# A change to a kernel

A Trainium2 kernel in raw Bass. Each change is traced through the code before it is run; then its result is given, and at the end why.

## The inputs

From the reference program:

~~~python
kernel_name = 'mk_adj_preln_d2_adj_64_abb032'
_drawn_inputs = setup_inputs
def setup_inputs(seed: int = 0):
    np.random.seed(seed)
    _w = jnp.asarray
    def _rec_inputs():
        import jax
        import jax.numpy as jnp
        _gk = jax.random.key(seed)
        x = -0.006082 + 1.001 * jax.random.normal(jax.random.fold_in(_gk, 1), (8192, 64), jnp.float32)
        _a = jax.random.bernoulli(jax.random.fold_in(_gk, 2), 0.000976562, (8192, 8192))
        _a = jnp.logical_or(_a, jnp.swapaxes(_a, -1, -2))
        _a = jnp.logical_or(_a, jnp.eye(8192, dtype=bool))
        adj = _a.astype(jnp.int32)
        return x, adj
    x, adj = _rec_inputs()
    def _L0_gnn_setup():
        import jax, jax.numpy as jnp
        import numpy as np
        ALPHA = 0.2
        NEG_INF = -9000000000000000.0
        key = jax.random.key(seed)
        k1, k2, k3, k4 = jax.random.split(key, 4)
        N, F_IN, F_OUT = (1024, 64, 64)
        h = jax.random.normal(k1, (N, F_IN), dtype=jnp.float32)
        adj = jax.random.randint(k2, (N, N), 0, 2, dtype=jnp.int32)
        lim_W = 1.414 * np.sqrt(6.0 / (F_IN + F_OUT))
        W = jax.random.uniform(k3, (F_IN, F_OUT), minval=-lim_W, maxval=lim_W, dtype=jnp.float32)
        lim_a = 1.414 * np.sqrt(6.0 / (2 * F_OUT + 1))
        a = jax.random.uniform(k4, (2 * F_OUT, 1), minval=-lim_a, maxval=lim_a, dtype=jnp.float32)
        return {'h': h, 'adj': adj, 'W': W, 'a': a}
    _L0_gnn_all = _L0_gnn_setup()
    _L0_gnn_in = {k: v for k, v in _L0_gnn_all.items() if k in ('W', 'a', )}
    del _L0_gnn_all
    def _L1_gnn_setup():
        import jax, jax.numpy as jnp
        import numpy as np
        N = 8192
        F_IN = 64
        F_OUT = 64
        ALPHA = 0.2
        NEG_INF = -9000000000000000.0
        key = jax.random.key(seed)
        k1, k2, k3, k4 = jax.random.split(key, 4)
        h = jax.random.normal(k1, (N, F_IN), dtype=jnp.float32)
        adj = jax.random.randint(k2, (N, N), 0, 2, dtype=jnp.int32)
        W = jax.random.normal(k3, (F_OUT, F_IN), dtype=jnp.float32) * (1.0 / np.sqrt(F_IN))
        a = jax.random.normal(k4, (2 * F_OUT,), dtype=jnp.float32) * (1.0 / np.sqrt(2 * F_OUT))
        return {'h': h, 'adj': adj, 'W': W, 'a': a}
    _L1_gnn_all = _L1_gnn_setup()
    _L1_gnn_in = {k: v for k, v in _L1_gnn_all.items() if k in ('W', 'a', )}
    del _L1_gnn_all
    return {
        "x": x,
        "adj": adj,
        "L0_gnn_W": _L0_gnn_in["W"],
        "L0_gnn_a": _L0_gnn_in["a"],
        "L1_gnn_W": _L1_gnn_in["W"],
        "L1_gnn_a": _L1_gnn_in["a"],
    }
def setup_inputs(seed=0):
    import zlib
    import numpy as np
    out = dict(_drawn_inputs(seed))
    spreads = {}
    factors = {}
    for name, (base, spread) in spreads.items():
        noise = np.random.default_rng([zlib.crc32(name.encode()), seed]).standard_normal(out[name].shape)
        drawn = base * np.exp(spread * noise) if base else spread * noise
        out[name] = jnp.asarray(drawn.astype(out[name].dtype))
    for name, factor in factors.items():
        out[name] = (out[name] * factor).astype(out[name].dtype)
    return out
~~~

## The kernel

This version passes the check below. Parts that the changes do not touch are left out, as marked.

~~~python
from contextlib import ExitStack
import numpy as np
import concourse.bass as bass
from concourse import mybir
ALU = mybir.AluOpType
ACT = mybir.ActivationFunctionType
AX = mybir.AxisListType
F32 = mybir.dt.float32
BF16 = mybir.dt.bfloat16
FP16 = mybir.dt.float16
FP8 = mybir.dt.float8e4
I32 = mybir.dt.int32
U16 = mybir.dt.uint16
U8 = mybir.dt.uint8
P = 128
# ... lines 16 to 18 left out
MARK = 0x40
MARKS = 0x4040
STEEP = 1e20
ONE8 = 0x38
# ... lines 23 to 26 left out
def gat2_kernel(nc, x, adj, w0, a0, w1, a1, out):
    N, F = x.shape
    TILES = N // P
# ... lines 30 to 75 stand in the diff
        def sem(name):
            return ctx.enter_context(nc.semaphore(name))
        x1 = nc.dram_tensor("x1_scratch", (N, F), F32)
        s_dram = nc.dram_tensor("s_scratch", (2, N), F32)
        d_dram = nc.dram_tensor("d_scratch", (2, N), F32)
        y_general = nc.dram_tensor("y_general", (2, N, F), F32)
        psum = ctx.enter_context(nc.psum_tensor("psum", [P, 8, 512], F32))
# ... lines 83 to 106 stand in the diff
        wrow = sb("wrow", [F, 2, F], F32)
# ... lines 108 to 111 left out
        mean = sb("mean", [P, TILES], F32)
# ... lines 113 to 124 stand in the diff
        beyond = sb("beyond", [P, 2], F32)
# ... lines 126 to 133 stand in the diff
        wh = work_f[:, 0:TILES * F].rearrange("p (t f) -> p t f", t=TILES)
        o = TILES * F
# ... lines 136 to 138 left out
        spare = natural.rearrange("p s w -> p (s w)").bitcast(F32).rearrange("p (t f) -> p t f", f=F)
        square = ([work_f[:, q * QT * F:(q + 1) * QT * F].rearrange("p (t f) -> p t f", t=QT) for q in range(4)],
                  [spare[:, (q % 2) * QT:(q % 2 + 1) * QT, :] for q in range(4)])
# ... lines 142 to 147 stand in the diff
        vhigh = work_f[:, TILES * F:2 * TILES * F].rearrange("p (c j) -> p c j", j=LW)
        scores = [vlow[:, c, :] if c < LC // 2 else vhigh[:, c - LC // 2, :] for c in range(LC)]
        nat = natural.rearrange("p s w -> p (s w)")
# ... lines 151 to 156 left out
        d_turned = small[0:TILES, P:2 * P]
        chunk_max = small[:, 2 * P:2 * P + LC]
# ... lines 159 to 166 stand in the diff
        waug_twice = sem("waug_twice")
# ... lines 168 to 192 left out
        seed_ready = sem("seed_ready")
# ... lines 194 to 200 stand in the diff
        row_in = sem("row_in")
        sign_ready = sem("sign_ready")
        signs_dve = sem("signs_dve")
        chunk_used = sem("chunk_used")
        unpacked = sem("unpacked")
        anded = sem("anded")
        masks_ready = sem("masks_ready")
        bank_done = sem("bank_done")
        bank_free = sem("bank_free")
        sums_free = sem("sums_free")
        neg_ready = sem("neg_ready")
        tanh_ready = sem("tanh_ready")
        finish_step = sem("finish_step")
        y_ready = sem("y_ready")
        xt_in = sem("xt_in")
        y_stored = sem("y_stored")
        def pair(name):
            return [sem(f"{name}_{l}") for l in range(2)]
# ... lines 219 to 230 left out
        gen_neg = pair("gen_neg")
        gen_tanh = pair("gen_tanh")
# ... lines 233 to 241 left out
        def settled(eng):
            eng.sem_inc(apart, 1)
# ... lines 244 to 248 left out
        def _(sp):
# ... lines 250 to 254 left out
            def load_x(L, q0, q1):
                src = src_of[L].rearrange("(t p) f -> p t f", p=P)
                for q in range(q0, q1):
                    sp.dma_start(xall[L][:, q * QT:(q + 1) * QT, :], src[:, q * QT:(q + 1) * QT, :]).then_inc(x_in[q], 16)
            def store_s(L):
                sp.wait_ge(s_copied, L + 1)
                sp.dma_start(s_dram[L].rearrange("(t p) -> t p", p=P), s_turned).then_inc(s_stored, 16)
# ... lines 262 to 277 stand in the diff
                sp.wait_ge(gen_d_stored[L], 16)
                with sp.Fori(0, TILES) as r:
# ... lines 280 to 290 left out
                    sp.dma_start(y_general[L].rearrange("(t p) f -> t p f", p=P)[bass.ds(r, 1)]
                                 .rearrange("t p f -> (t p) f"), y_gen).then_inc(gen_y_stored[L], 16)
                    sp.wait_ge(gen_y_stored[L], (r + 1) * 16)
                    settled(sp)
            def replace(L, q0, q1, nth):
                rows = slice(q0 * QT * P, q1 * QT * P)
# ... lines 297 to 306 stand in the diff
            store_s(0)
# ... lines 308 to 310 left out
            for k in range(1, GT):
                load_adj(GT + k, (GT + k) * STEPS)
            with sp.Fori(2, GROUPS) as g:
# ... lines 314 to 323 stand in the diff
            sp.wait_ge(y_stored, 16 * GROUPS)
            when_unsafe(sp, 0, lambda: replace(0, EARLY, 4, 2))
            load_x(1, EARLY, 4)
            store_s(1)
# ... lines 328 to 338 stand in the diff
            act.sem_inc(stored, 2)
            act.sem_inc(bank_free, GT)
            def store_words(g, k):
                r = g * GT + k
                act.wait_ge(packed, (r + 1) * STEPS + NAT)
                settled(act)
                nc.scalar.copy(words[:, :, bass.ds(r * WPT, WPT)],
                               psum[:, 4 + k % 2, 0:TILES * WPT].rearrange("p (t w) -> p t w", t=TILES)
                               ).then_inc(stored, 1)
# ... lines 348 to 380 left out
            def general(L):
                act.wait_ge(gen_d_turn[L], 1)
                nc.scalar.copy(d_turned, psum[0:TILES, TURN[L] + 1, 0:P]).then_inc(gen_d_copied[L], 1)
                with act.Fori(0, TILES) as r:
                    for c in range(LC):
                        act.wait_ge(gen_scores[L], r * LC + (c + 1))
                        settled(act)
                        nc.scalar.activation(scores[c], scores[c], ACT.Exp, bias=minus_max).then_inc(gen_probs[L], 1)
                    for c in range(LC):
# ... lines 390 to 392 left out
                        nc.scalar.copy(probs_t, psum[:, 0:2, :].rearrange("p b (t i) -> p (b t) i", i=P)
# ... lines 394 to 440 stand in the diff
            prepare(0)
            when_unsafe(act, 0, lambda: general(0))
            group(0, 0, ALL, True)
            with act.Fori(1, GROUPS - 2) as g:
# ... lines 445 to 451 stand in the diff
            normalise(1, 1)
            rectify(1, EARLY * QB, GROUPS)
# ... lines 454 to 463 stand in the diff
            pool.wait_ge(const_pool, 1)
# ... lines 465 to 491 stand in the diff
            dve.sem_inc(sums_free, 1)
            links = [0]
            def link(ins):
                links[0] += 1
                ins.then_inc(chain, 1)
                dve.wait_ge(chain, links[0])
            def constants():
# ... lines 499 to 502 left out
                nc.vector.memset(seed_w[:, :], 0.0).then_inc(const_dve, 1)
# ... lines 504 to 517 left out
                nc.vector.tensor_copy(waug[0:F, :, 0, F:F + 2], psum[0:F, 1, 0:4].rearrange("p (l k) -> p l k", l=2))
# ... lines 519 to 527 stand in the diff
                def spread_of(q):
                    t = slice(q * QT, (q + 1) * QT)
                    dve.wait_ge(squared, 4 * L + q + 1)
                    nc.vector.tensor_reduce(var[:, t], square[L][q], AX.X, ALU.add).then_inc(var_sums, 1)
                    if L == 1:
                        dve.sem_inc(squares_used, 1)
                for q in range(q0, q1):
# ... lines 535 to 538 left out
                    nc.vector.tensor_tensor(xall[L][:, t, :], xall[L][:, t, :],
                                            mean[:, t].unsqueeze(2).to_broadcast((P, QT, F)),
                                            ALU.add).then_inc(centred, 1)
# ... lines 542 to 546 left out
                nc.vector.tensor_scalar(var[:, t], var[:, t], 1.0 / F, EPS, ALU.mult, ALU.add).then_inc(var_ready, 1)
# ... lines 548 to 633 left out
            def plant(L):
                done = [0]
                def step(ins):
# ... lines 637 to 643 left out
                for part in range(3):
# ... lines 645 to 647 left out
                    if part:
                        ins = nc.vector.scalar_tensor_tensor(seed_sum[:, :], seed_part[:, :], ident[:, part:part + 1],
                                                             seed_sum[:, :], ALU.mult, ALU.add)
                    else:
# ... lines 652 to 658 stand in the diff
                dve.sem_inc(gen_masked[L], 1)
                with dve.Fori(0, TILES) as r:
                    done = [0]
                    def link(ins):
                        done[0] += 1
                        ins.then_inc(gen_step[L], 1)
                        dve.wait_ge(gen_step[L], r * GEN_STEPS + done[0])
                    for c in range(LC):
# ... lines 667 to 671 left out
                        dve.sem_inc(gen_masked[L], 1)
# ... lines 673 to 679 left out
                    for c in range(LC):
# ... lines 681 to 683 left out
                        dve.sem_inc(gen_scores[L], 1)
# ... lines 685 to 688 left out
                    link(nc.vector.tensor_reduce(row_sum, chunk_sum, AX.X, ALU.add))
# ... lines 690 to 714 stand in the diff
                        b_out[:, :, :, b, :], w, abs(up), MARKS,
# ... lines 716 to 804 stand in the diff
            constants()
# ... lines 806 to 824 left out
            take_wh(1, EARLY)
# ... lines 826 to 835 stand in the diff
            pe.sem_inc(chunk_used, TOG)
# ... lines 837 to 847 left out
                pe.wait_ge(waug_twice, 16)
# ... lines 849 to 855 stand in the diff
                for j in range(LT):
                    t = (s % STEPS) * LT + j
                    ins = nc.tensor.matmul(psum[:, 4 + k % 2, t * WPT:(t + 1) * WPT],
                                           natural[:, s % NAT, j * P:(j + 1) * P].bitcast(FP8), pack_w[:, :],
                                           start=True, stop=True)
                ins.then_inc(packed, 1)
# ... lines 862 to 907 left out
            def general(L):
                nc.tensor.transpose(psum[0:TILES, TURN[L] + 1, 0:P], sd[:, :, 1], ident[:, :]).then_inc(gen_d_turn[L], 1)
                pe.sem_inc(gen_mm[L], 1)
                with pe.Fori(0, TILES) as r:
                    for c in range(LC):
# ... lines 913 to 920 left out
                        for k in range(LT):
                            t = c * LT + k
# ... lines 923 to 959 stand in the diff
            for L in range(2):
# ... lines 961 to 965 left out
                pe.wait_ge(seed_ready, L + 1)
                if L == 0:
                    with pe.Fori(0, GROUPS - 2) as g:
                        group(0, g, ALL)
# ... lines 970 to 976 stand in the diff
    import concourse.bacc as _bacc
# ... lines 978 to 989 left out
~~~

## The check

Each version is built for the chip and then run in the instruction-level simulator with its race detector on. The run must end, and the outputs must be finite and agree with the reference within bounds. A version can fail by a data race, a semaphore race, a deadlock, NaN or inf, wrong values, a read of memory that it has not written, or a refusal by the build. The simulator fills memory that was never written with NaN and refuses most reads of bytes that still belong to an earlier tile.

## Change 1, to the kernel above

~~~diff
--- before.py
+++ after.py
@@ -30,46 +30,61 @@
     GT = 4
     GROUP = GT * P
     GROUPS = N // GROUP
-    CT = 8
-    CHUNKS = TILES // CT
-    UT = 16
-    UNPACKED = 4
-    UNPACKS = TILES // UT
-    CPU = UT // CT
+    GTS = (4, 8)
+    LGROUPS = tuple(TILES // gt for gt in GTS)
+    CTS = (8, 4)
+    CHUNKS = tuple(TILES // ct for ct in CTS)
+    UTS = (32, 16)
+    UNPACKED = 2
+    CPU = 4
+    BLOCK = CTS[0] * GTS[0] * P
+    LAYER = (0, LGROUPS[0] * CHUNKS[0])
     WPT = P // BITS
     LW = 1024
     LT = LW // P
     STEPS = N // LW
     GSTEPS = GT * STEPS
-    PACE = GSTEPS // CHUNKS
+    PACE = GSTEPS // CHUNKS[0]
     AHEAD = 2 * PACE
     NAT = 8
-    DVE_SIGNS = 2
+    STAGES = 8
+    DVE_SIGNS = (2, 1)
     H = F + 1
     PARTS = 2
-    COLS = (0, 2 * H, 4 * H)
+    PIECE = PARTS * H
+    COLS = (0, PIECE, 2 * PIECE, 3 * PIECE)
     TOP = 2.0 ** 14
     QT = TILES // 4
     QB = QT // GT
     SB = 8
     SPLITS = TILES // SB
     TOG = 4
-    UNSHARED = (GROUPS - 1) * CHUNKS
     EARLY = 3
     SPANS = (((0, 4),), ((0, EARLY), (EARLY, 4)))
     TURN = (0, 4)
     PROJ = (2, 6)
     ALL = 2 * GSTEPS
     FINISH = 6
-    assert GSTEPS == 2 * GROUPS and NAT == 8 and AHEAD == 8
-    assert UNPACKS % UNPACKED == 0 and CHUNKS % TOG == 0
+    assert GSTEPS == 2 * GROUPS and NAT == 8 and AHEAD == 8 and STAGES == 8
+    assert all(c % TOG == 0 and u == CPU * ct and BLOCK == ct * gt * P
+               for c, u, ct, gt in zip(CHUNKS, UTS, CTS, GTS))
     def steps_at(c, limit):
         return [s for s in range(AHEAD + c * PACE, AHEAD + (c + 1) * PACE) if s < limit]
     def words_at(c, limit):
         done = [s + 1 for s in range(AHEAD + (c - 2) * PACE, AHEAD + (c - 1) * PACE) if (s + 1) % STEPS == 0]
         return [d // STEPS - 1 for d in done if d <= limit]
-    def shared(L, g):
-        return L == 1 or isinstance(g, int) and g == GROUPS - 1
+    def shared(L, g, c):
+        return c % 4 != 3 if L == 1 else isinstance(g, int) and g == GROUPS - 1
+    def shared_up_to(L, g, c):
+        if L == 0:
+            return c + 1
+        per_group = sum(shared(1, 0, k) for k in range(CHUNKS[1]))
+        return g * per_group + (CHUNKS[0] + sum(shared(1, 0, k) for k in range(c + 1)))
+    def chunk(L, g, c):
+        return g * CHUNKS[L] + (LAYER[L] + c)
+    def where(L, r, e):
+        q = 2 * r + e if L == 1 else 3 * r + e
+        return q // 3, q % 3
     with ExitStack() as ctx:
         def sb(name, shape, dt):
             return ctx.enter_context(nc.sbuf_tensor(name, shape, dt))
@@ -83,24 +98,25 @@
         words = sb("words", [P, TILES, N // BITS], U16)
         parts = (sb("parts_d", [P, TILES, PARTS, H], FP16),
                  sb("parts_g", [P, TILES, PARTS, H], FP16))
-        work = sb("work", [P, UNPACKED * UT * GROUP], U8)
-        toggle = sb("toggle", [P, TOG * CT * GROUP], U8)
-        stage = sb("stage", [P, 4, LW], I32)
+        work = sb("work", [P, UNPACKED * CPU * BLOCK], U8)
+        toggle = sb("toggle", [P, TOG * BLOCK], U8)
+        stage = sb("stage", [P, STAGES, LW], I32)
         natural = sb("natural", [P, NAT, LW], U8)
-        s_row = sb("s_row", [P, 2, GROUP], F32)
-        sums = sb("sums", [P, GT, 2 * PARTS, H], F32)
-        total = sb("total", [P, GT, H], F32)
-        x_tile = sb("x_tile", [P, GT, F], F32)
-        y_tile = sb("y_tile", [P, GT, F], F32)
-        hneg = sb("hneg", [P, GT, F], F32)
-        th = sb("th", [P, GT, F], F32)
-        ex = sb("ex", [P, GT, F], F32)
-        tmp = sb("tmp", [P, GT, F], F32)
-        rden = sb("rden", [P, GT, 1], F32)
+        s_row0 = sb("s_row", [P, 2, GROUP], F32)
+        sums0 = sb("sums", [P, GT, 2 * PARTS, H], F32)
+        total0 = sb("total", [P, GT, H], F32)
+        x_tile0 = sb("x_tile", [P, GT, F], F32)
+        y_tile0 = sb("y_tile", [P, GT, F], F32)
+        hneg0 = sb("hneg", [P, GT, F], F32)
+        th0 = sb("th", [P, GT, F], F32)
+        ex0 = sb("ex", [P, GT, F], F32)
+        tmp0 = sb("tmp", [P, GT, F], F32)
+        rden0 = sb("rden", [P, GT, 1], F32)
+        rden1 = sb("rden1", [P, GTS[1], 1], F32)
         ident = sb("ident", [P, P], F32)
         pack_w = sb("pack_w", [P, WPT], BF16)
         ones_w = sb("ones_w", [P, P], BF16)
-        seed_w = sb("seed_w", [P, COLS[2]], BF16)
+        seed_w = sb("seed_w", [P, COLS[3]], BF16)
         seed = sb("seed", [P, H], F32)
         seed_part = sb("seed_part", [P, H], BF16)
         seed_sum = sb("seed_sum", [P, H], F32)
@@ -113,12 +129,10 @@
         var = sb("var", [P, TILES], F32)
         std = sb("std", [P, TILES], F32)
         rstd = sb("rstd", [P, TILES], F32)
-        newton = sb("newton", [P, TILES], F32)
         sd = sb("sd", [P, TILES, 2], F32)
         dg = sb("dg", [P, 2, TILES], F32)
         uv = sb("uv", [P, 2, TILES], F32)
         steep_d = sb("steep_d", [P, TILES], F32)
-        zc = sb("zc", [P, 4, TILES], F32)
         tops = sb("tops", [P, 3], F32)
         top = sb("top", [P, 3], F32)
         block_top = sb("block_top", [P, GROUPS], F32)
@@ -126,8 +140,30 @@
         unsafe = sb("unsafe", [P, 2], I32)
         shift = sb("shift", [P, 4], F32)
         minus_d = sb("minus_d", [P, TILES], F32)
-        bits = work.rearrange("p (s j i) -> p s j i", s=UNPACKED, j=UT)
-        tog = toggle.rearrange("p (s j i) -> p s j i", s=TOG, j=CT)
+        bits = [work.rearrange("p (s j i) -> p s j i", s=UNPACKED, j=ut) for ut in UTS]
+        tog = [toggle.rearrange("p (s j i) -> p s j i", s=TOG, j=ct) for ct in CTS]
+        stage_f = stage.rearrange("p s w -> p (s w)").bitcast(F32)
+        big = GTS[1]
+        at = [0]
+        def later(width):
+            at[0] += width
+            assert at[0] <= STAGES * LW
+            return stage_f[:, at[0] - width:at[0]]
+        s_row1 = later(2 * big * P).rearrange("p (s i) -> p s i", s=2)
+        sums1 = later(big * 2 * PARTS * H).rearrange("p (t k h) -> p t k h", t=big, k=2 * PARTS)
+        total1 = later(big * H).rearrange("p (t h) -> p t h", t=big)
+        x_tile1, y_tile1, hneg1, th1, ex1, tmp1 = [later(big * F).rearrange("p (t f) -> p t f", t=big) for _ in range(6)]
+        s_rows = (s_row0, s_row1)
+        sums_of = (sums0, sums1)
+        total_of = (total0, total1)
+        x_tiles = (x_tile0, x_tile1)
+        y_tiles = (y_tile0, y_tile1)
+        hneg_of = (hneg0, hneg1)
+        th_of = (th0, th1)
+        ex_of = (ex0, ex1)
+        tmp_of = (tmp0, tmp1)
+        rden_of = (rden0, rden1)
+        sums = sums0
         xall = (toggle[:, 0:4 * TILES * F].bitcast(F32).rearrange("p (t f) -> p t f", t=TILES),
                 stage.rearrange("p s w -> p (s w)")[:, 0:TILES * F].bitcast(F32).rearrange("p (t f) -> p t f", t=TILES))
         work_f = work[:, :].bitcast(F32)
@@ -142,6 +178,8 @@
         s_turned = sums[0:TILES, :, :, :].rearrange("p a b c -> p (a b c)")[:, 0:P]
         hot = sums[:, :, :, :].rearrange("p a b c -> p (a b c)")[:, 0:P]
         power = sums[:, :, :, :].rearrange("p a b c -> p (a b c)")[:, P:2 * P]
+        newton = sums[:, :, :, :].rearrange("p a b c -> p (a b c)")[:, 7 * P:7 * P + TILES]
+        zc = sums[:, :, :, :].rearrange("p a b c -> p (a b c)")[:, 5 * P:7 * P].rearrange("p (k t) -> p k t", k=4)
         packing_sum = sums[:, :, :, :].rearrange("p a b c -> p (a b c)")[:, 2 * P:2 * P + WPT]
         LC = 8
         vlow = toggle[:, :].bitcast(F32).rearrange("p (c j) -> p c j", j=LW)
@@ -159,8 +197,8 @@
         chunk_sum = small[:, 2 * P + LC:2 * P + 2 * LC]
         col = [small[:, 3 * P + k:3 * P + k + 1] for k in range(6)]
         s_cur, row_max, row_leak, minus_max, row_sum, row_inv = col
-        x_gen = tmp[:, 0, :]
-        y_gen = y_tile[:, 0, :]
+        x_gen = tmp0[:, 0, :]
+        y_gen = y_tile0[:, 0, :]
         const_in = sem("const_in")
         const_pool = sem("const_pool")
         const_dve = sem("const_dve")
@@ -194,7 +232,7 @@
         scaled = [sem("scaled_dve"), sem("scaled_pool")]
         hi_ready = [sem("hi_dve"), sem("hi_pool")]
         parts_ready = [sem("parts_dve"), sem("parts_pool")]
-        stage_in = [sem(f"stage_in{s}") for s in range(4)]
+        stage_in = [sem(f"stage_in{s}") for s in range(STAGES)]
         conv = sem("conv")
         packed = sem("packed")
         stored = sem("stored")
@@ -262,16 +300,18 @@
                 sp.wait_ge(s_stored, 16 * (L + 1))
             def load_adj(row_tile, first_step, steps=range(STEPS)):
                 for s in steps:
-                    slot = s % 4
+                    slot = s % STAGES
                     sp.wait_ge(conv, first_step + (s + 1))
                     sp.dma_start(stage[:, slot, :], adj_t[bass.ds(row_tile, 1), :, s, :].rearrange("r p w -> (r p) w")
                                  ).then_inc(stage_in[slot], 16)
             def load_row(L, g):
-                gg = g + L * GROUPS
+                gg = g + L * LGROUPS[0]
+                rows = GTS[L] * P
                 if not (isinstance(g, int) and g + L == 0):
                     sp.wait_ge(row_in, gg * 16)
-                sp.dma_start(s_row[:, g % 2, :] if isinstance(g, int) else s_row[:, bass.ds(g % 2, 1), :].rearrange("p o i -> p (o i)"),
-                             s_dram[L:L + 1, bass.ds(g * GROUP, GROUP)].to_broadcast((P, GROUP))).then_inc(row_in, 16)
+                into = s_rows[L]
+                sp.dma_start(into[:, g % 2, :] if isinstance(g, int) else into[:, bass.ds(g % 2, 1), :].rearrange("p o i -> p (o i)"),
+                             s_dram[L:L + 1, bass.ds(g * rows, rows)].to_broadcast((P, rows))).then_inc(row_in, 16)
             def general(L):
                 sp.wait_ge(gen_d_copied[L], 1)
                 sp.dma_start(d_dram[L].rearrange("(t p) -> t p", p=P), d_turned).then_inc(gen_d_stored[L], 16)
@@ -297,10 +337,9 @@
                 sp.dma_start(dst_of[L][rows, :], y_general[L][rows, :]).then_inc(gen_fixed[L], 16)
                 sp.wait_ge(gen_fixed[L], 16 * nth)
             load_x(0, 0, 4)
-            load_adj(0, 0, range(4))
+            load_adj(0, 0, range(STEPS))
             sp.wait_ge(const_dve, 4)
             sp.dma_start(waug[F:2 * F, :, 1, :], waug[0:F, :, 0, :]).then_inc(waug_twice, 16)
-            load_adj(0, 0, range(4, STEPS))
             with sp.Fori(1, GT) as r:
                 load_adj(r, r * STEPS)
             load_adj(GT, GSTEPS)
@@ -314,10 +353,10 @@
                 for k in range(GT):
                     load_adj(g * GT + k, (g * GT + k) * STEPS)
                     if k == GT // 2:
-                        sp.wait_ge(masks_ready, (g - 1) * CHUNKS)
+                        sp.wait_ge(masks_ready, (g - 1) * CHUNKS[0])
                         settled(sp)
                         load_row(0, g)
-            sp.wait_ge(conv, GROUPS * GSTEPS + 4)
+            sp.wait_ge(conv, GROUPS * GSTEPS + STAGES)
             sp.wait_ge(y_stored, 16 * EARLY * QB)
             when_unsafe(sp, 0, lambda: replace(0, 0, EARLY, 1))
             load_x(1, 0, EARLY)
@@ -328,11 +367,11 @@
             when_unsafe(sp, 1, lambda: general(1))
             load_row(1, 0)
             load_row(1, 1)
-            with sp.Fori(2, GROUPS) as g:
-                sp.wait_ge(masks_ready, (g + GROUPS - 1) * CHUNKS)
+            with sp.Fori(2, LGROUPS[1]) as g:
+                sp.wait_ge(masks_ready, (g - 1) * CHUNKS[1] + LAYER[1])
                 settled(sp)
                 load_row(1, g)
-            sp.wait_ge(y_stored, 2 * 16 * GROUPS)
+            sp.wait_ge(y_stored, 16 * (LGROUPS[0] + LGROUPS[1]))
             when_unsafe(sp, 1, lambda: replace(1, 0, 4, 1))
         @block.scalar
         def _(act):
@@ -394,47 +433,52 @@
                                        ).then_inc(gen_lhs[L], 1)
                     act.wait_ge(gen_neg[L], r + 1)
                     settled(act)
-                    nc.scalar.activation(th[:, 0, :], hneg[:, 0, :], ACT.Tanh, scale=0.5).then_inc(gen_tanh[L], 1)
+                    nc.scalar.activation(th0[:, 0, :], hneg0[:, 0, :], ACT.Tanh, scale=0.5).then_inc(gen_tanh[L], 1)
                 act.wait_ge(gen_y[L], TILES)
             def signs(L, g, c):
-                n = (g + L * GROUPS) * CHUNKS + c
+                n = chunk(L, g, c)
                 act.wait_ge(chunk_used, n + 1)
-                slot = g % 2
-                row = s_row[:, slot, :] if isinstance(g, int) else s_row[:, bass.ds(slot, 1), :].rearrange("p o i -> p (o i)")
+                row = (s_rows[L][:, g % 2, :] if isinstance(g, int)
+                       else s_rows[L][:, bass.ds(g % 2, 1), :].rearrange("p o i -> p (o i)"))
                 settled(act)
-                for j in range(CT - DVE_SIGNS if shared(L, g) else CT):
-                    t = c * CT + j
-                    ins = nc.scalar.activation(tog[:, c % TOG, j, :], row, ACT.Relu,
+                for j in range(CTS[L] - DVE_SIGNS[L] if shared(L, g, c) else CTS[L]):
+                    t = c * CTS[L] + j
+                    ins = nc.scalar.activation(tog[L][:, c % TOG, j, :], row, ACT.Relu,
                                                scale=STEEP, bias=steep_d[:, t:t + 1])
                 ins.then_inc(sign_ready, 1)
-            def take_sums(L, g):
-                gg = g + L * GROUPS
-                act.wait_ge(sums_free, gg + 1)
-                for r in range(GT):
-                    act.wait_ge(bank_done, gg * GT + r + 1)
+            def take_sums(L, g, r0, r1):
+                if r0 == 0:
+                    act.wait_ge(sums_free, g + (L * LGROUPS[0] + 1))
+                for r in range(r0, r1):
+                    act.wait_ge(bank_done, g * GTS[L] + (L * TILES + r + 1))
                     settled(act)
                     for e in range(2):
-                        ins = nc.scalar.activation(sums[:, r, PARTS * e:PARTS * (e + 1), :].rearrange("p k h -> p (k h)"),
-                                                   psum[:, r, COLS[e]:COLS[e + 1]], ACT.Copy,
-                                                   scale=uv[:, e, bass.ds(g * GT + r, 1)])
+                        bank, third = where(L, r, e)
+                        ins = nc.scalar.activation(sums_of[L][:, r, PARTS * e:PARTS * (e + 1), :].rearrange("p k h -> p (k h)"),
+                                                   psum[:, bank, COLS[third]:COLS[third + 1]], ACT.Copy,
+                                                   scale=uv[:, e, bass.ds(g * GTS[L] + r, 1)])
                     ins.then_inc(bank_free, 1)
             def tanh(L, g):
-                gg = g + L * GROUPS
-                act.wait_ge(neg_ready, gg + 1)
+                act.wait_ge(neg_ready, g + (L * LGROUPS[0] + 1))
                 settled(act)
-                nc.scalar.activation(th[:, :, :], hneg[:, :, :], ACT.Tanh, scale=0.5)
-                nc.scalar.activation(ex[:, :, :], hneg[:, :, :], ACT.Exp).then_inc(tanh_ready, 1)
+                nc.scalar.activation(th_of[L][:, :, :], hneg_of[L][:, :, :], ACT.Tanh, scale=0.5)
+                nc.scalar.activation(ex_of[L][:, :, :], hneg_of[L][:, :, :], ACT.Exp).then_inc(tanh_ready, 1)
             def group(L, g, limit, first):
-                act.wait_ge(row_in, (g + L * GROUPS + 1) * 16)
-                for c in range(CHUNKS):
+                act.wait_ge(row_in, (g + (L * LGROUPS[0] + 1)) * 16)
+                for c in range(CHUNKS[L]):
                     signs(L, g, c)
-                    for k in words_at(c, limit):
-                        store_words(g + 1, k)
+                    if L == 0:
+                        for k in words_at(c, limit):
+                            store_words(g + 1, k)
                     if not first:
-                        if c == 1:
-                            take_sums(L, g - 1)
-                        if c == 5:
-                            tanh(L, g - 1)
+                        if L == 0 and c == 1:
+                            take_sums(0, g - 1, 0, GTS[0])
+                        if L == 0 and c == 5:
+                            tanh(0, g - 1)
+                        if L == 1 and c in (1, 2):
+                            take_sums(1, g - 1, 4 * (c - 1), 4 * c)
+                        if L == 1 and c == 9:
+                            tanh(1, g - 1)
             act.wait_ge(const_dve, 2)
             normalise(0, 0)
             rectify(0, 0, GROUPS)
@@ -445,7 +489,7 @@
                 group(0, g, ALL, False)
             group(0, GROUPS - 2, GSTEPS, False)
             group(0, GROUPS - 1, 0, False)
-            take_sums(0, GROUPS - 1)
+            take_sums(0, GROUPS - 1, 0, GTS[0])
             tanh(0, GROUPS - 1)
             normalise(1, 0)
             rectify(1, 0, EARLY * QB)
@@ -454,10 +498,10 @@
             prepare(1)
             when_unsafe(act, 1, lambda: general(1))
             group(1, 0, 0, True)
-            with act.Fori(1, GROUPS) as g:
+            with act.Fori(1, LGROUPS[1]) as g:
                 group(1, g, 0, False)
-            take_sums(1, GROUPS - 1)
-            tanh(1, GROUPS - 1)
+            take_sums(1, LGROUPS[1] - 1, 0, GTS[1])
+            tanh(1, LGROUPS[1] - 1)
         @block.gpsimd
         def _(pool):
             nc.gpsimd.memset(ident[:, :], 0.0).then_inc(const_pool, 1)
@@ -465,27 +509,28 @@
             nc.gpsimd.affine_select(out=ident[:, :], in_=ident[:, :], compare_op=ALU.not_equal, fill=1.0, base=0,
                                     pattern=[[-1, P]], channel_multiplier=1).then_inc(const_pool, 1)
             def move(L, g):
-                gg = g + L * GROUPS
+                gg = g + L * LGROUPS[0]
+                gt = GTS[L]
                 src = src_of[L].rearrange("(t p) f -> p t f", p=P)
                 dst = dst_of[L].rearrange("(t p) f -> p t f", p=P)
                 if not (isinstance(g, int) and gg == 0):
                     pool.wait_ge(finish_step, gg * FINISH)
                 settled(pool)
-                pool.dma_start(x_tile[:, :, :], src[:, bass.ds(g * GT, GT), :]).then_inc(xt_in, 16)
+                pool.dma_start(x_tiles[L][:, :, :], src[:, bass.ds(g * gt, gt), :]).then_inc(xt_in, 16)
                 pool.wait_ge(y_ready, gg + 1)
                 settled(pool)
-                pool.dma_start(dst[:, bass.ds(g * GT, GT), :], y_tile[:, :, :]).then_inc(y_stored, 16)
+                pool.dma_start(dst[:, bass.ds(g * gt, gt), :], y_tiles[L][:, :, :]).then_inc(y_stored, 16)
                 pool.wait_ge(y_stored, (gg + 1) * 16)
             for L in range(2):
                 pool.wait_ge(dmax_part, L + 1)
                 nc.gpsimd.partition_all_reduce(top[:, :], tops[:, :], P,
                                                bass.bass_isa.ReduceOp.max).then_inc(dmax_ready, 1)
                 move(L, 0)
-                with pool.Fori(1, GROUPS) as g:
+                with pool.Fori(1, LGROUPS[L]) as g:
                     move(L, g)
         @block.vector
         def _(dve):
-            dve.sem_inc(conv, 4)
+            dve.sem_inc(conv, STAGES)
             dve.sem_inc(wh_free, 2)
             dve.sem_inc(parts_ready[0], 2)
             dve.sem_inc(parts_ready[1], 2)
@@ -519,9 +564,9 @@
                 nc.vector.tensor_copy(waug[0:F, 0, 0, 0:F], wrow[:, 0, :])
                 nc.vector.tensor_copy(waug[0:F, 1, 0, 0:F], wcol[:, 1, :]).then_inc(const_dve, 1)
             def convert(eights, s):
-                dve.wait_ge(stage_in[s % 4], (eights * 2 + (s // 4 + 1)) * 16)
+                dve.wait_ge(stage_in[s % STAGES], (eights + (s // STAGES + 1)) * 16)
                 dve.wait_ge(packed, eights * 8 + (s + 1))
-                nc.vector.tensor_scalar(natural[:, s % NAT, :], stage[:, s % 4, :], 0, float(ONE8),
+                nc.vector.tensor_scalar(natural[:, s % NAT, :], stage[:, s % STAGES, :], 0, float(ONE8),
                                         ALU.is_gt, ALU.mult).then_inc(conv, 1)
             def normalise(L, span):
                 q0, q1 = SPANS[L][span]
@@ -652,7 +697,8 @@
                         ins = nc.vector.tensor_scalar(seed_sum[:, :], seed_part[:, :], ident[:, 0:1], None, ALU.mult)
                 step(ins)
                 nc.vector.tensor_copy(seed_w[:, COLS[0]:COLS[0] + H], seed_sum[:, :])
-                nc.vector.tensor_copy(seed_w[:, COLS[1]:COLS[1] + H], seed_sum[:, :]).then_inc(seed_ready, 1)
+                nc.vector.tensor_copy(seed_w[:, COLS[1]:COLS[1] + H], seed_sum[:, :])
+                nc.vector.tensor_copy(seed_w[:, COLS[2]:COLS[2] + H], seed_sum[:, :]).then_inc(seed_ready, 1)
                 nc.vector.memset(seed[:, F:H], SEED)
             GEN_STEPS = 5 * LC + 6 + 3 * LC + 3 + 7
             def general(L):
@@ -690,25 +736,27 @@
                     link(nc.vector.reciprocal(row_inv, row_sum))
                     dve.wait_ge(gen_mm[L], (r + 1) * LC + 1)
                     link(nc.vector.tensor_scalar(y_gen, psum[:, 2, 0:F], row_inv, None, ALU.mult))
-                    nc.vector.tensor_scalar(hneg[:, 0, :], y_gen, 0.0, None, ALU.min).then_inc(gen_neg[L], 1)
+                    nc.vector.tensor_scalar(hneg0[:, 0, :], y_gen, 0.0, None, ALU.min).then_inc(gen_neg[L], 1)
                     dve.wait_ge(gen_tanh[L], r + 1)
-                    link(nc.vector.tensor_scalar(hneg[:, 0, :], th[:, 0, :], -0.5, 0.5, ALU.mult, ALU.add))
-                    link(nc.vector.reciprocal(hneg[:, 0, :], hneg[:, 0, :]))
-                    link(nc.vector.tensor_tensor(hneg[:, 0, :], hneg[:, 0, :], th[:, 0, :], ALU.mult))
+                    link(nc.vector.tensor_scalar(hneg0[:, 0, :], th0[:, 0, :], -0.5, 0.5, ALU.mult, ALU.add))
+                    link(nc.vector.reciprocal(hneg0[:, 0, :], hneg0[:, 0, :]))
+                    link(nc.vector.tensor_tensor(hneg0[:, 0, :], hneg0[:, 0, :], th0[:, 0, :], ALU.mult))
                     link(nc.vector.tensor_scalar(y_gen, y_gen, 0.0, None, ALU.max))
-                    link(nc.vector.tensor_tensor(y_gen, y_gen, hneg[:, 0, :], ALU.add))
+                    link(nc.vector.tensor_tensor(y_gen, y_gen, hneg0[:, 0, :], ALU.add))
                     dve.wait_ge(gen_x_in[L], (r + 1) * 16)
                     link(nc.vector.tensor_tensor(y_gen, y_gen, x_gen, ALU.add))
                     dve.sem_inc(gen_y[L], 1)
                     assert done[0] == GEN_STEPS, done[0]
             def unpack(L, g, u):
-                n = (g + L * GROUPS) * CHUNKS + (u - UNPACKED + 1) * CPU
+                n = chunk(L, g, (u - 1) * CPU)
                 if not (isinstance(g, int) and n <= 0):
                     dve.wait_ge(chunk_used, n + TOG)
-                w = words[:, u * UT:(u + 1) * UT, bass.ds(g * (GT * WPT), GT * WPT)].rearrange(
-                    "p t (k m) -> p t k m", k=GT)
-                b_out = work[:, (u % UNPACKED) * UT * GROUP:(u % UNPACKED + 1) * UT * GROUP].bitcast(U16).rearrange(
-                    "p (t k b m) -> p t k b m", t=UT, k=GT, b=8)
+                gt, ut = GTS[L], UTS[L]
+                half = CPU * BLOCK
+                w = words[:, u * ut:(u + 1) * ut, bass.ds(g * (gt * WPT), gt * WPT)].rearrange(
+                    "p t (k m) -> p t k m", k=gt)
+                b_out = work[:, (u % UNPACKED) * half:(u % UNPACKED + 1) * half].bitcast(U16).rearrange(
+                    "p (t k b m) -> p t k b m", t=ut, k=gt, b=8)
                 for b in range(8):
                     up = 6 - b
                     ins = nc.vector.tensor_scalar(
@@ -716,89 +764,97 @@
                         ALU.logical_shift_left if up >= 0 else ALU.logical_shift_right, ALU.bitwise_and)
                 ins.then_inc(unpacked, 1)
             def own_signs(L, g, c):
-                gg = g + L * GROUPS
-                dve.wait_ge(chunk_used, gg * CHUNKS + c + 1)
-                dve.wait_ge(row_in, (gg + 1) * 16)
-                row = (s_row[:, g % 2, :] if isinstance(g, int)
-                       else s_row[:, bass.ds(g % 2, 1), :].rearrange("p o i -> p (o i)"))
-                for j in range(CT - DVE_SIGNS, CT):
-                    t = c * CT + j
-                    ins = nc.vector.tensor_scalar(tog[:, c % TOG, j, :], row, minus_d[:, t:t + 1], float(MARK),
+                dve.wait_ge(chunk_used, chunk(L, g, c) + 1)
+                dve.wait_ge(row_in, (g + (L * LGROUPS[0] + 1)) * 16)
+                row = (s_rows[L][:, g % 2, :] if isinstance(g, int)
+                       else s_rows[L][:, bass.ds(g % 2, 1), :].rearrange("p o i -> p (o i)"))
+                for j in range(CTS[L] - DVE_SIGNS[L], CTS[L]):
+                    t = c * CTS[L] + j
+                    ins = nc.vector.tensor_scalar(tog[L][:, c % TOG, j, :], row, minus_d[:, t:t + 1], float(MARK),
                                                   ALU.is_gt, ALU.mult)
                 ins.then_inc(signs_dve, 1)
             def masks(L, g, c, between):
-                n = (g + L * GROUPS) * CHUNKS + c
-                edge = bits[:, (c // CPU) % UNPACKED, (c % CPU) * CT:(c % CPU + 1) * CT, :].rearrange(
+                n = chunk(L, g, c)
+                edge = bits[L][:, (c // CPU) % UNPACKED, (c % CPU) * CTS[L]:(c % CPU + 1) * CTS[L], :].rearrange(
                     "p j i -> p (j i)").bitcast(I32)
-                pos = tog[:, c % TOG, :, :].rearrange("p j i -> p (j i)").bitcast(I32)
-                if shared(L, g):
+                pos = tog[L][:, c % TOG, :, :].rearrange("p j i -> p (j i)").bitcast(I32)
+                if shared(L, g, c):
                     if c == 0:
                         own_signs(L, g, 0)
-                    dve.wait_ge(signs_dve, n - UNSHARED + 1)
+                    dve.wait_ge(signs_dve, shared_up_to(L, g, c))
                 between(0)
                 dve.wait_ge(sign_ready, n + 1)
                 if c % CPU == 0:
-                    dve.wait_ge(unpacked, (g + L * GROUPS) * UNPACKS + c // CPU + 1)
+                    dve.wait_ge(unpacked, g * (CHUNKS[L] // CPU) + ((LAYER[L] + c) // CPU + 1))
                 nc.vector.tensor_tensor(pos, edge, pos, ALU.bitwise_and).then_inc(anded, 1)
                 between(1)
-                if shared(L, g) and c + 1 < CHUNKS:
+                if c + 1 < CHUNKS[L] and shared(L, g, c + 1):
                     own_signs(L, g, c + 1)
                 dve.wait_ge(anded, n + 1)
                 nc.vector.tensor_tensor(edge, edge, pos, ALU.bitwise_xor).then_inc(masks_ready, 1)
                 between(2)
             def finish(L, g, step):
-                gg = g + L * GROUPS
+                gg = g + L * LGROUPS[0]
+                gt = GTS[L]
                 before = gg * FINISH
+                parts4, sum1, inv, h, hn = sums_of[L], total_of[L], rden_of[L], tmp_of[L], hneg_of[L]
                 if step == 0:
-                    dve.wait_ge(bank_free, (gg + 1) * GT + GT)
-                    nc.vector.tensor_tensor(sums[:, :, 0:2, :], sums[:, :, 0:2, :], sums[:, :, 2:4, :],
+                    dve.wait_ge(bank_free, g * gt + (L * TILES + gt + GT))
+                    nc.vector.tensor_tensor(parts4[:, :, 0:2, :], parts4[:, :, 0:2, :], parts4[:, :, 2:4, :],
                                             ALU.add).then_inc(finish_step, 1)
                 if step == 1:
                     dve.wait_ge(finish_step, before + 1)
-                    nc.vector.tensor_tensor(total[:, :, :], sums[:, :, 0, :], sums[:, :, 1, :],
+                    nc.vector.tensor_tensor(sum1[:, :, :], parts4[:, :, 0, :], parts4[:, :, 1, :],
                                             ALU.add).then_inc(finish_step, 1)
                 if step == 2:
                     dve.wait_ge(finish_step, before + 2)
                     dve.sem_inc(sums_free, 1)
-                    nc.vector.reciprocal(rden[:, :, :], total[:, :, F:H]).then_inc(finish_step, 1)
+                    nc.vector.reciprocal(inv[:, :, :], sum1[:, :, F:H]).then_inc(finish_step, 1)
                 if step == 3:
                     dve.wait_ge(finish_step, before + 3)
-                    nc.vector.tensor_tensor(tmp[:, :, :], total[:, :, 0:F], rden[:, :, :].to_broadcast((P, GT, F)),
+                    nc.vector.tensor_tensor(h[:, :, :], sum1[:, :, 0:F], inv[:, :, :].to_broadcast((P, gt, F)),
                                             ALU.mult).then_inc(finish_step, 1)
                 if step == 4:
                     dve.wait_ge(finish_step, before + 4)
-                    nc.vector.tensor_scalar(hneg[:, :, :], tmp[:, :, :], 0.0, None, ALU.min).then_inc(neg_ready, 1)
+                    nc.vector.tensor_scalar(hn[:, :, :], h[:, :, :], 0.0, None, ALU.min).then_inc(neg_ready, 1)
                 if step == 5:
                     dve.wait_ge(tanh_ready, gg + 1)
-                    nc.vector.scalar_tensor_tensor(hneg[:, :, :], ex[:, :, :], 1.0, th[:, :, :], ALU.add,
+                    nc.vector.scalar_tensor_tensor(hn[:, :, :], ex_of[L][:, :, :], 1.0, th_of[L][:, :, :], ALU.add,
                                                    ALU.mult).then_inc(finish_step, 1)
                 if step == 6:
                     dve.wait_ge(xt_in, (gg + 1) * 16)
-                    nc.vector.scalar_tensor_tensor(tmp[:, :, :], tmp[:, :, :], 0.0, x_tile[:, :, :], ALU.max,
+                    nc.vector.scalar_tensor_tensor(h[:, :, :], h[:, :, :], 0.0, x_tiles[L][:, :, :], ALU.max,
                                                    ALU.add).then_inc(finish_step, 1)
                 if step == 7:
                     dve.wait_ge(finish_step, before + FINISH)
                     if not (isinstance(g, int) and gg == 0):
                         dve.wait_ge(y_stored, gg * 16)
-                    nc.vector.tensor_tensor(y_tile[:, :, :], hneg[:, :, :], tmp[:, :, :], ALU.add).then_inc(y_ready, 1)
+                    nc.vector.tensor_tensor(y_tiles[L][:, :, :], hn[:, :, :], h[:, :, :], ALU.add).then_inc(y_ready, 1)
             def finish_between(L, g, c, k):
-                if c == 3:
-                    finish(L, g, k)
-                if c == 4 and k < 2:
-                    finish(L, g, 3 + k)
-                if c == 6 and k > 0:
-                    finish(L, g, 4 + k)
-                if c == 7 and k == 0:
-                    finish(L, g, 7)
+                if L == 0:
+                    if c == 3:
+                        finish(0, g, k)
+                    if c == 4 and k < 2:
+                        finish(0, g, 3 + k)
+                    if c == 6 and k > 0:
+                        finish(0, g, 4 + k)
+                    if c == 7 and k == 0:
+                        finish(0, g, 7)
+                elif k == 1:
+                    if 5 <= c < 10:
+                        finish(1, g, c - 5)
+                    if 12 <= c < 15:
+                        finish(1, g, c - 7)
             def group(L, g, limit, first):
                 if L == 0:
                     dve.wait_ge(stored, g * GT + (GT + 2))
-                for c in range(CHUNKS):
+                for c in range(CHUNKS[L]):
                     if c % CPU == 0:
                         unpack(L, g, c // CPU)
                     def between(k):
-                        for s in steps_at(c, limit)[(0, 1, 2)[k]:(1, 2, PACE)[k]]:
-                            convert((g + 1) * (GSTEPS // 8), s)
+                        if L == 0:
+                            for s in steps_at(c, limit)[(0, 1, 2)[k]:(1, 2, PACE)[k]]:
+                                convert((g + 1) * (GSTEPS // 8), s)
                         if not first:
                             finish_between(L, g - 1, c, k)
                     masks(L, g, c, between)
@@ -826,10 +882,10 @@
             prepare(1)
             when_unsafe(dve, 1, lambda: general(1))
             group(1, 0, 0, True)
-            with dve.Fori(1, GROUPS) as g:
+            with dve.Fori(1, LGROUPS[1]) as g:
                 group(1, g, 0, False)
             for step in range(8):
-                finish(1, GROUPS - 1, step)
+                finish(1, LGROUPS[1] - 1, step)
         @block.tensor
         def _(pe):
             pe.sem_inc(packed, NAT)
@@ -849,7 +905,7 @@
             def pack(g, s):
                 step = g * GSTEPS + s
                 k = s // STEPS
-                pe.wait_ge(conv, step + 5)
+                pe.wait_ge(conv, step + (STAGES + 1))
                 if s % STEPS == 0:
                     pe.wait_ge(stored, g * GT + k + 1)
                 settled(pe)
@@ -923,37 +979,51 @@
                             ins = nc.tensor.matmul(psum[:, 2, 0:F], probs_t[:, k, :], wh[:, t, :],
                                                    start=t == 0, stop=t == TILES - 1)
                         ins.then_inc(gen_mm[L], 1)
+            def seed_bank(L, g, r):
+                if L == 0:
+                    pe.wait_ge(bank_free, g * GT + (r + 1))
+                    nc.tensor.matmul(psum[:, r, 0:COLS[2]], ones_w[:, :], seed_w[:, 0:COLS[2]],
+                                     start=True, stop=False, skip_group_check=True)
+                else:
+                    for e in range(2):
+                        bank, third = where(1, r, e)
+                        if third == 0:
+                            top_r = min((3 * bank + 2) // 2, GTS[1] - 1)
+                            pe.wait_ge(bank_free, g * GTS[1] + (TILES + GT - GTS[1] + top_r + 1))
+                            width = COLS[min(3, 2 * GTS[1] - 3 * bank)]
+                            nc.tensor.matmul(psum[:, bank, 0:width], ones_w[:, :], seed_w[:, 0:width],
+                                             start=True, stop=False, skip_group_check=True)
             def group(L, g, limit):
-                gg = g + L * GROUPS
-                for c in range(CHUNKS):
-                    n = gg * CHUNKS + c
-                    for s in steps_at(c, limit)[:2]:
-                        pack(g + 1, s)
+                for c in range(CHUNKS[L]):
+                    n = chunk(L, g, c)
+                    if L == 0:
+                        for s in steps_at(c, limit)[:2]:
+                            pack(g + 1, s)
                     pe.wait_ge(masks_ready, n + 1)
                     settled(pe)
-                    for r in range(GT):
+                    for r in range(GTS[L]):
                         if c == 0:
-                            pe.wait_ge(bank_free, gg * GT + r + 1)
-                            nc.tensor.matmul(psum[:, r, 0:COLS[2]], ones_w[:, :], seed_w[:, :],
-                                             start=True, stop=False, skip_group_check=True)
-                        for j in range(CT):
-                            t = c * CT + j
-                            for e, mask in ((0, tog[:, c % TOG, j, r * P:(r + 1) * P]),
-                                            (1, bits[:, (c // CPU) % UNPACKED, (c % CPU) * CT + j, r * P:(r + 1) * P])):
-                                ins = nc.tensor.matmul(psum[:, r, COLS[e]:COLS[e + 1]], mask.bitcast(FP8),
+                            seed_bank(L, g, r)
+                        for j in range(CTS[L]):
+                            t = c * CTS[L] + j
+                            for e, mask in ((0, tog[L][:, c % TOG, j, r * P:(r + 1) * P]),
+                                            (1, bits[L][:, (c // CPU) % UNPACKED, (c % CPU) * CTS[L] + j, r * P:(r + 1) * P])):
+                                bank, third = where(L, r, e)
+                                ins = nc.tensor.matmul(psum[:, bank, COLS[third]:COLS[third + 1]], mask.bitcast(FP8),
                                                        parts[e][:, t, :, :].rearrange("p k h -> p (k h)"),
-                                                       start=False, stop=(c == CHUNKS - 1 and j == CT - 1),
+                                                       start=False, stop=(c == CHUNKS[L] - 1 and j == CTS[L] - 1),
                                                        skip_group_check=True)
-                        if c == CHUNKS - 1 and r < GT - 1:
+                        if c == CHUNKS[L] - 1 and r < GTS[L] - 1:
                             ins.then_inc(bank_done, 1)
-                    if c == CHUNKS - 1:
+                    if c == CHUNKS[L] - 1:
                         ins.then_inc(chunk_used, 1)
                         pe.wait_ge(chunk_used, n + 1 + TOG)
                         pe.sem_inc(bank_done, 1)
                     else:
                         ins.then_inc(chunk_used, 1)
-                    for s in steps_at(c, limit)[2:]:
-                        pack(g + 1, s)
+                    if L == 0:
+                        for s in steps_at(c, limit)[2:]:
+                            pack(g + 1, s)
             constants()
             prepare(0)
             when_unsafe(pe, 0, lambda: general(0))
@@ -970,7 +1040,7 @@
                     group(0, GROUPS - 2, GSTEPS)
                     group(0, GROUPS - 1, 0)
                 else:
-                    with pe.Fori(0, GROUPS) as g:
+                    with pe.Fori(0, LGROUPS[1]) as g:
                         group(1, g, 0)
 _INS = ["x", "adj", "L0_gnn_W", "L0_gnn_a", "L1_gnn_W", "L1_gnn_a"]
 def kernel(**inputs):
~~~

### Trace

1. The diff in order.
   - Constants: per-layer GTS (4, 8), CTS (8, 4), CHUNKS (8, 16), UTS (32, 16), LGROUPS (16, 8), STAGES 8, COLS with a third region, and helpers `chunk`, `where`, `shared_up_to`.
   - Allocations: `stage` doubled, `seed_w` widened, `rden1` added. The other layer-1 tiles are carved from `stage`, and `newton` and `zc` move into `sums`.
   - Sync: eight `stage_in` semaphores, new `masks_ready` counts.
   - Scalar: `signs`, `take_sums` split by row tile, `tanh`.
   - GpSimd: `move` with 8-tile groups.
   - Vector: `convert`, `unpack`, `own_signs`, `masks`, `finish`.
   - Tensor: `pack`, `seed_bank`, and matmuls into PSUM banks given by `where`.

2. Does the carving fit and stay free of live bytes? s_row1 is 2048 words, sums1 8·4·65 = 2080 (to 4128), total1 520 (to 4648), six tiles of 512 (to 7720), under 8192. `xall[1]` covers words 0..4095. `load_row(1, 0)` follows `store_s(1)` and its `s_stored` wait. The printed layout makes s a product of the projected x, so the reads of `xall[1]` lie before it. x_tile1 starts at word 4648, outside `xall[1]`, and its DMA waits `dmax_part` 2, after all conversions. Closed.

3. `work` is 2·4·4096 = 32768 bytes and was 4·16·512 = 32768. `toggle` stays at 16384. `newton` takes columns 896..959 and `zc` 640..895 of the 1040 in `sums0`, disjoint from `hot`, `power` and `packing_sum`. Could `newton` for layer 1 hit live layer-0 sums? The scalar engine squares for layer 1 only after `tanh(0, GROUPS - 1)`, which needs `neg_ready` from finish step 4, after steps 0 and 1 read the sums. The exact lines using `newton` and defining `small` are left out. Nothing printed conflicts.

4. Stage ring. `conv` starts at 8. Loading step n waits n+1, that is n-7 conversions, so step n-8 has left slot n%8. Step 0 waits 1, step 7 waits 8 (met by the start value), step 511 waits 512. `convert` waits (eights + s//8 + 1)·16: with eights 4 and s = 0 this is 80, the fifth load of slot 0. `pack` waits step+9, matching the start value 8. All agree.

5. Unpacking. Unit u waits `chunk_used >= n + TOG` with n = chunk(L, g, (u-1)·4), so all chunks that read the same half have ended. For L=0, g=1, u=0, n=4: chunks 0..3 complete, and they used half 0. For L=1, g=0, u=0, n=124: chunks through 123 complete. `unpacked` targets: layer 0 gives 2 per group, total 32, and (128+0)//4+1 = 33 for the first of layer 1. Consistent.

6. Shared signs. Layer 0 shares 8 chunks. Layer 1 shares 12 per group. For g=0, c=0 the target is 9; c=2 gives 11; c=4, issued inside `masks` of chunk 3, gives 12. For g=7, c=14 it is 84+8+12 = 104, the total number issued. In layer 1 Scalar writes j 0..2 and Vector j 3 in shared chunks. Layer 1's chunks with c%4 == 3 are written wholly by Scalar. Closed.

7. Row slots. `load_row(1, g)` waits (g-1)·16+128 masks, the end of group g-2. Masks follow both engines' sign reads. `row_in` goes 256, 272 and so on, with each DMA waiting for the former one.

8. Finish order. Layer 1: steps 0..4 at c=5..9, steps 5..7 at c=12..14. `bank_free` target g·8+64+8+4 at g=0 is 76 = 4+64+8. `tanh` comes after signs 9 and neg_ready arrives in masks 9, before tanh_ready is needed at 12. `sums_free` target g+17 is met by step 2 of the preceding group. No cycle.

9. Seeding. `where(1, r, e)` is q=2r+e: bank 0 holds r0e0, r0e1, r1e0; bank 1 holds r1e1, r2e0, r2e1; bank 2 holds r3e0, r3e1, r4e0; bank 5 holds only r7e1. Width is 390 columns for banks 0..4 and COLS[1]=130 for bank 5; one bank has 512. top_r is 1, 2, 4, 5, 7, 7, and the wait g·8+60+top_r+1 means the previous group's top_r was copied out. So one start=True per bank comes after every read of that bank. The Trainium skill's PSUM page says such a start clears written bits over the whole bank; with one seed per bank the three regions then accumulate properly.

10. The reverse direction: can Scalar read a bank that Tensor still writes? In the last chunk the loop runs r=0..7, and "if c == CHUNKS[L] - 1 and r < GTS[L] - 1: ins.then_inc(bank_done, 1)" fires after each r. `take_sums` waits g·8+64+r+1, then reads `psum[:, bank, ...]` for both e. For r=0 it reads bank 0 columns 0..259 as soon as r=0 is done. Tensor goes straight on to r=1, whose e=0 matmuls write bank 0 columns 260..389. Does anything hold either engine? Tensor has no wait between r=0 and r=1 at c=15, as `seed_bank` runs only at c=0. In its loop over r Scalar waits only for `bank_done`; `settled` is Scalar's own increment and orders nothing against Tensor's later work.

11. Does it happen in time? In group g, `take_sums` comes after signs(1), whose `chunk_used` wait n+1 needs only chunk 13 of group g-1, so Scalar can be there while chunk 15 runs. For the last group, `take_sums(1, LGROUPS[1] - 1, 0, GTS[1])` follows the last signs with nothing between, so Scalar sits at the wait when r=0 ends. r=1 is 8 matmuls of 130 columns, four of them to bank 0, while the copy of 260 columns runs some 200 ns or more. Further pairs: r=1 read (banks 0, 1) against r=2 writes (bank 1), and r=3 (bank 2) against r=4. The PSUM page of the Trainium skill states that a Tensor write and a Scalar read in one bank and quadrant collide even at disjoint columns, and asks for guarding by bank.

12. Layer 0 does not have this: q=3r+e puts each r in its own bank r. The layer-1 sharing is new with this diff.

13. Weighing: counts, slots and seeds close. The open place is the bank-0 read after r=0 with r=1 still being written, met in layer 1 with no ordering edge. Values would otherwise be right, since columns are disjoint. The forecast is a PSUM bank conflict, with doubt only about whether the checker judges by bank or by bytes.

Verdict before the run: it fails with a data race (chance of passing: 27 in 100).

### Result

The version failed with a data race.

~~~text
PsumBankConflict: PSUM bank conflict (core 0): Activation READ(psum) and the earlier PE WRITE(psum) both use PSUM bank 0, partitions 0-31, and nothing orders them: the earlier instruction is PE instruction #13483 and engine Activation is only synchronized with PE instructions through #13476.
Prior Instruction I-9636 :  PE Matmult out=[dt.float32@psum_set+260:[[4096, 128], [1, 130]]] in=[dt.float16@parts_d_set+8190:[[8320, 128], [1, 130]], dt.float8e4@toggle_set+15488:[[16384, 128], [1, 128]]] start_tensor_calc=False stop_tensor_calc=True tile_size=(128, 128) tile_position=(0, 0) 
Current Instruction I-1976 : ACT Activation out=[dt.float32@stage_set+2048:[[8192, 128], [1, 130]]] in=[dt.float32@psum_set:[[4096, 128], [1, 130]], 0, dt.float32@uv_set:R[Activation_tmp_1974][[128, 128], [1, 1]], 0] func=ActivationFunctionType.Copy 
~~~

## Trying a fix

Steps 10 and 11 found it: Activation's `psum_set` read of r=0 is synchronized through PE #13476, while PE #13483 writes r=1 at `psum_set+260`, also bank 0. Each copy must wait until the last row tile touching its banks is done.

~~~diff
--- before.py
+++ after.py
@@ -451,5 +451,6 @@
                     act.wait_ge(sums_free, g + (L * LGROUPS[0] + 1))
                 for r in range(r0, r1):
-                    act.wait_ge(bank_done, g * GTS[L] + (L * TILES + r + 1))
+                    last = r if L == 0 else min((3 * where(1, r, 1)[0] + 2) // 2, GTS[1] - 1)
+                    act.wait_ge(bank_done, g * GTS[L] + (L * TILES + last + 1))
                     settled(act)
                     for e in range(2):
~~~

For r = 0 to 7 the wait now names row tiles 1, 2, 2, 4, 5, 5, 7 and 7, the last writers of the banks read; layer 0 keeps its counts. The next group's seeds already wait for `bank_free`. Tensor finishes its last chunk without needing these copies, so no cycle arises, and the largest count is unchanged. The remaining risk is a second fault hidden behind this one, in the tiles carved from `stage` or in left-out lines. Chance of passing: 82 in 100.

The patched version passed the check.

The run confirms that the waits for row tiles 1, 2, 2, 4, 5, 5, 7 and 7 clear the bank conflict; the patched version was not run on a chip. The patch cures the fault. It leaves layer 0 alone. It orders slightly more than the rule needs: one wait serves both copies of a row tile, so for r=1 and r=4 the e=0 copy, whose bank has its last writer in that same row tile, also waits for row tile 2 or 5. "Each copy must wait until the last row tile touching its banks is done" holds for the pair of copies behind one wait, and for each copy alone with its own bank. No second fault showed, so the risk named for `stage` did not arise in this check.

## Why change 1 failed

The deciding rule comes from the message and from the Trainium skill's PSUM page: a TensorE write and a ScalarE read in one bank and quadrant collide even at disjoint columns. Colliding reads mostly get wrong data, so on a chip the copied sums could be wrong and the run could end with status 1004. In the former kernel each row tile had its own bank, so `r + 1` was enough.

The trace in hindsight. The forecast was right. Step 10 decided it, with the bank map of step 9.

Step 9 is false for g=0: "the wait g·8+60+top_r+1 means the previous group's top_r was copied out". For bank 0 it is 62, while the copy of r=0 in layer 0's last group brings `bank_free` to 65. That order comes from another printed wait: before the seeds of g=0 Tensor waits for `masks_ready` 129, Vector's masks for that chunk wait for `sign_ready` 129, and Scalar issues those signs only after `tanh(0, GROUPS - 1)`, whose `neg_ready` needs finish step 0 and its `bank_free` 68, that is, every copy of layer 0. For g ≥ 1 the formula holds.

The result settles step 13's doubt: the checker judges by bank. Step 11's further pairs (r=1 against r=2, r=3 against r=4) are likewise ordered in the patched version. Step 2 on `xall[1]` and step 3 on `small` rested on left-out lines.

To carry over. When a change packs accumulators of several row tiles into one PSUM bank, check that each completion wait before a copy out covers the last tile that writes any bank and quadrant being read, not just the tile being copied.
